# A change to a kernel

A Trainium2 kernel in raw Bass. Each change is traced through the code before it is run; then its result is given, and at the end why.

## The inputs

From the reference program:

~~~python
kernel_name = 'mk_macaron_d1_jaxref_r2_974712'
_drawn_inputs = setup_inputs
def setup_inputs(seed: int=0):
    np.random.seed(seed)
    _w = jnp.asarray
    def _L0_attn_setup():
        import jax, jax.numpy as jnp
        import numpy as np
        B, S, DIM, H = (2, 1024, 512, 16)
        D = DIM // H
        def _xavier(key, shape):
            a = float(np.sqrt(6.0 / (shape[0] + shape[1])))
            return jax.random.uniform(key, shape, minval=-a, maxval=a, dtype=jnp.float32)
        def _split_heads(t):
            b, s, _ = t.shape
            return t.reshape(b, s, H, D).transpose(0, 2, 1, 3).reshape(b * H, s, D)
        key = jax.random.key(seed)
        ks = jax.random.split(key, 8)
        x = jax.random.normal(ks[0], (B, S, DIM), dtype=jnp.float32)
        Wq = _xavier(ks[1], (DIM, DIM))
        Wk = _xavier(ks[2], (DIM, DIM))
        Wv = _xavier(ks[3], (DIM, DIM))
        Wo = _xavier(ks[4], (DIM, DIM))
        bq = jax.random.normal(ks[5], (DIM,), dtype=jnp.float32) * 0.02
        bk = jax.random.normal(ks[6], (DIM,), dtype=jnp.float32) * 0.02
        bv = jax.random.normal(ks[7], (DIM,), dtype=jnp.float32) * 0.02
        bo = jnp.zeros((DIM,), dtype=jnp.float32)
        return {'x': x, 'Wq': Wq, 'bq': bq, 'Wk': Wk, 'bk': bk, 'Wv': Wv, 'bv': bv, 'Wo': Wo, 'bo': bo}
    _L0_attn_in = _L0_attn_setup()
    def _L0_ffn_setup():
        import jax, jax.numpy as jnp
        import numpy as np
        B, S, D, E, H, K = (64, 1024, 512, 32, 2048, 8)
        key = jax.random.key(seed)
        k0, k1, k2, k3 = jax.random.split(key, 4)
        x = jax.random.normal(k0, (B, S, D), jnp.float32)
        gate_w = jax.random.normal(k1, (E, D), jnp.float32) * (1.0 / np.sqrt(D))
        gate_b = jnp.zeros((E,), jnp.float32)
        w1 = jax.random.normal(k2, (E, D + 1, H), jnp.float32) * (1.0 / np.sqrt(D + 1))
        w2 = jax.random.normal(k3, (E, H + 1, D), jnp.float32) * (1.0 / np.sqrt(H + 1))
        return {'x': x, 'gate_w': gate_w, 'gate_b': gate_b, 'w1': w1, 'w2': w2}
    _L0_ffn_in = _L0_ffn_setup()
    _d = {'L0_attn_x': _L0_attn_in['x'], 'L0_attn_Wq': _L0_attn_in['Wq'], 'L0_attn_bq': _L0_attn_in['bq'], 'L0_attn_Wk': _L0_attn_in['Wk'], 'L0_attn_bk': _L0_attn_in['bk'], 'L0_attn_Wv': _L0_attn_in['Wv'], 'L0_attn_bv': _L0_attn_in['bv'], 'L0_attn_Wo': _L0_attn_in['Wo'], 'L0_attn_bo': _L0_attn_in['bo'], 'L0_ffn_gate_w': _L0_ffn_in['gate_w'], 'L0_ffn_gate_b': _L0_ffn_in['gate_b'], 'L0_ffn_w1': _L0_ffn_in['w1'], 'L0_ffn_w2': _L0_ffn_in['w2']}
    _x0 = _d['L0_attn_x']
    _d['L0_attn_x'] = jax.random.normal(jax.random.fold_in(jax.random.key(seed), 1), (8, 1024, 512), dtype=_x0.dtype)
    del _x0
    return _d
def setup_inputs(seed=0):
    import zlib
    import numpy as np
    out = dict(_drawn_inputs(seed))
    spreads = {'L0_attn_bo': (0.0, 0.1), 'L0_ffn_gate_b': (0.0, 2.0)}
    factors = {'L0_attn_bq': 64.0, 'L0_attn_bk': 64.0, 'L0_attn_bv': 2.881}
    for name, (base, spread) in spreads.items():
        noise = np.random.default_rng([zlib.crc32(name.encode()), seed]).standard_normal(out[name].shape)
        drawn = base * np.exp(spread * noise) if base else spread * noise
        out[name] = jnp.asarray(drawn.astype(out[name].dtype))
    for name, factor in factors.items():
        out[name] = (out[name] * factor).astype(out[name].dtype)
    return out
~~~

## The kernel

This version passes the check below. Parts that the changes do not touch are left out, as marked.

~~~python
import concourse.bass as bass
from concourse import mybir
from contextlib import ExitStack
class Engine:
    def __init__(self, eng):
        self.eng, self.met = eng, {}
    def wait_ge(self, sem, value):
        if value > self.met.get(id(sem), 0):
            self.eng.wait_ge(sem, value)
            self.met[id(sem)] = value
    def dma_start(self, out, in_):
        return self.eng.dma_start(out, in_)
def macaron_block(nc, x, Wq, bq, Wk, bk, Wv, bv, Wo, bo, gate_w, gate_b, w1, w2, out):
    F = mybir.dt.float32
# ... lines 15 to 18 left out
    B, S, D, E, H = 8, 1024, 512, 32, 2048
    NT = B * S // 128
    LOWEST = -3.4028234663852886e38
    EPS = 1e-5
    xtd = nc.dram_tensor("xt_scratch", (B * S // 512, 128, 4, 512), F).ap()
# ... lines 24 to 26 left out
    xs = x.rearrange("b (c p) d -> (b c) p d", p=128)
# ... lines 28 to 31 left out
    with ctx:
# ... lines 33 to 37 left out
        ps = ctx.enter_context(nc.psum_tensor("ps", [128, 8, 512], F))
        def sem(name):
            return ctx.enter_context(nc.semaphore(name))
# ... lines 41 to 43 left out
            def take(self, n):
                self.at += n
                assert self.at <= CUT or self.at - n >= CUT
                return big[:, self.at - n:self.at] if self.at <= CUT else big2[:, self.at - n - CUT:self.at - CUT]
        SLOT = 4096
        w_at = 4 * SLOT
        xg_at = w_at + 3 * SLOT
        a = Area(xg_at + SLOT)
        m_at = a.at
        M = [a.take(2048).rearrange("p (h t) -> p h t", h=2) for _ in range(2)]
# ... lines 54 to 59 left out
        IDN, TRI = a.take(128), a.take(128)
        tri_at = a.at
        a.take(256)
        GT = a.take(128).rearrange("p (k e) -> p k e", k=4)
        BK, BO = a.take(512), a.take(512)
        sm_at = a.at
        SM = a.take(384)
        wo_at = a.at
        WO = a.take(2048).rearrange("p (k n) -> p k n", k=4)
        os_at = a.at
# ... lines 70 to 75 left out
        xs_at = a.at
        a.take(2048)
        oc_at = a.at
        a.take(2048)
        MT = a.take(256).rearrange("p (c e) -> p c e", c=8)
        assert a.at <= SIZE
        def at(p, n):
            t = Area(p)
            return t.take(n)
# ... lines 85 to 87 left out
        WTH = [halves(f"wth{m}", w_at + 2048 * m, 2048).rearrange("p (k n) -> p k n", k=4) for m in range(3)]
        WTL = [halves(f"wtl{m}", w_at + 6144 + 2048 * m, 2048).rearrange("p (k n) -> p k n", k=4) for m in range(3)]
# ... lines 90 to 94 left out
        KH, KL, ATH, ATL = (halves(f"s{i}", wo_at + 512 * i, 512) for i in range(4))
        UPTO, AFTER = (halves(f"tri{i}", tri_at + 128 * i, 128) for i in range(2))
# ... lines 97 to 103 stand in the diff
        MS = [s.take(1024) for _ in range(2)]
        X1 = [s.take(512) for _ in range(4)]
# ... lines 106 to 111 left out
        L = [at(xs_at, 1024), s.take(1024)]
# ... lines 113 to 116 left out
        KV = [n3.take(128) for _ in range(2)]
        XT3 = [n3.take(512).rearrange("p (k t) -> p k t", k=4) for _ in range(2)]
# ... lines 119 to 130 stand in the diff
        PICK, RANK = M[0][:, 0, :], M[0][:, 1, :]
        WT = [BK[:, 32 * i:32 * i + 32] for i in range(16)]
        ST6 = [SM[:, 8 * i:8 * i + 6] for i in range(4)]
        MV = [SM[:, 32 + 4 * i:34 + 4 * i] for i in range(4)]
        VE = [SM[:, 48 + i:49 + i] for i in range(4)]
        RS = [SM[:, 52 + i:53 + i] for i in range(4)]
        NHALF = SM[:, 56:57]
        GB = SM[:, 57:58]
        HALF = SM[:, 58:59]
        T8 = SM[:, 64:72]
        NMX = SM[:, 72:73]
        SUM = SM[:, 73:74]
        NM = [SM[:, 76 + i:77 + i] for i in range(2)]
# ... lines 144 to 151 stand in the diff
        SQ2 = [SM[:, 230 + i:231 + i] for i in range(2)]
        ROW0 = [SM[:, 232 + h:233 + h] for h in range(2)]
# ... lines 154 to 158 left out
        NG = NT // 4
        def sem(name):
            return ctx.enter_context(nc.semaphore(name))
# ... lines 162 to 168 stand in the diff
        d_mt, d_pick, d_fs = sem("d_mt"), sems("d_pick", 2), sem("d_fs")
# ... lines 170 to 178 stand in the diff
        s_used, s_hg, s_htT, s_ht, s_pt, s_sel, s_o = (sem(n) for n in (
            "s_used", "s_hg", "s_htT", "s_ht", "s_pt", "s_sel", "s_o"))
        s_wT, s_wth, s_wtl, s_bo, s_bo2, s_xsh, s_xsl, s_pu, s_pea, s_ped = (sem(n) for n in (
            "s_wT", "s_wth", "s_wtl", "s_bo", "s_bo2", "s_xsh", "s_xsl", "s_pu", "s_pea", "s_ped"))
        s_oc, s_ocT, s_och, s_ocl, s_ow, s_os = (sem(n) for n in (
            "s_oc", "s_ocT", "s_och", "s_ocl", "s_ow", "s_os"))
        s_c, s_x1, s_tk, s_tqv, s_x1sq, s_x1ve, s_x1rs, s_x1b = (sem(n) for n in (
# ... lines 186 to 192 left out
        s_op, s_x2, s_x2sq, s_x2ve, s_x2rs, s_x2n, s_g3T, s_xt3, s_lg3, s_L3, s_fin, s_fout = (
            sem(n) for n in ("s_op", "s_x2", "s_x2sq", "s_x2ve", "s_x2rs", "s_x2n", "s_g3T", "s_xt3", "s_lg3",
# ... lines 195 to 198 left out
        before = {}
        for g in range(8 * E):
# ... lines 201 to 210 stand in the diff
            return max(0, min((k - 1) // 4, NT // 4))
        def steps(k, first):
            return 8 + max(0, min((k - first) // 8 + 1, B))
        def quad(b):
# ... lines 215 to 225 stand in the diff
            for j in range(4):
                t = nc.tensor.transpose(ps[:, k, 128 * j:128 * j + 128], src[:, 128 * j:128 * j + 128], IDN[:, :])
            return t
        def tt(o, p, q, op):
            return nc.vector.tensor_tensor(o, p, q, op)
# ... lines 231 to 262 left out
        def keybias_pool(pool):
            pool.wait_ge(d_bias, 16 * 11)
            pool.wait_ge(s_rs4, NG)
            nc.gpsimd.tensor_tensor(BK, BK, BQ, ALU.add).then_inc(s_bk, 1)
        def consts_act(act):
            act.wait_ge(s_cst, 7)
            nc.scalar.copy(UPTO, TRI).then_inc(s_tri, 1)
# ... lines 270 to 322 stand in the diff
            act.wait_ge(s_mtok, e + 1)
            act.wait_ge(s_mend, e)
            nc.scalar.copy(PR3[e // 8], ps[:, k, :]).then_inc(s_pr3, 1)
        def merge_end_pe(pe, e, k):
            pe.wait_ge(s_pr3, e + 1)
            for j in range(4):
                t = nc.tensor.transpose(ps[:, k, 128 * j:128 * j + 128],
                                        PR3[e // 8].rearrange("p (c k) -> p k c", k=4)[:, j, :], IDN[:, :])
            t.then_inc(s_mend, 1)
        def merge_end_dve(dve, e, k):
            dve.wait_ge(s_mend, e + 1)
            if e >= 8:
                dve.wait_ge(s_used, 4 * E - 2)
            nc.vector.tensor_reduce(
                MG[:, :, 0:256].rearrange("p k (e b) -> p k e b", b=8)[:, :, :, e % 8],
# ... lines 338 to 363 stand in the diff
            for j in range(4):
# ... lines 365 to 478 stand in the diff
            if part < 2:
                src = w1[e, 0:512, :].rearrange("(p k) n -> p k n", k=4)[:, 2 * part:2 * part + 2, :]
                dst = ring[slot].rearrange("p (k n) -> p k n", k=2)
            else:
                src = w2[e, 0:2048, :].rearrange("(j c i) n -> c j (i n)", j=4, i=4)[:, 2 * part - 4:2 * part - 2, :]
                dst = ring[slot].rearrange("p (j n) -> p j n", j=2)
            if before[g] is not None:
                sp.wait_ge(s_used, before[g] + 1)
            sp.dma_start(dst, src).then_inc(d_ring[slot], 16)
# ... lines 488 to 493 left out
        def load_biases(sp):
            load_b1(sp)
            load_b2(sp)
            for t_, s_ in ((BQ, bq), (BK, bk), (BO, bo)):
                sp.dma_start(t_, s_.partition_broadcast(128)).then_inc(d_bias, 16)
            for g in range(4):
# ... lines 500 to 512 stand in the diff
        def store_mt(sp, b):
            sp.wait_ge(s_mt, 8 + b + 1)
            sp.dma_start(xmd[S * b:S * b + S, D:XW].rearrange("(c p) e -> p c e", p=128), MT).then_inc(d_mt, 16)
# ... lines 516 to 526 stand in the diff
                    if (g + ahead) // (4 * E) == p:
                        load_chunk(sp, g + ahead)
                if p == 0 and e % 2 == 1 and 2 <= e // 2 + 1 < NT // 4:
                    load_xg(sp, e // 2 + 1)
        def experts_pe(pe, p):
            pe.wait_ge(d_b1, 64 * p + 64)
            pe.wait_ge(s_mg, 8 * p + 8)
            for e in range(E):
# ... lines 535 to 539 left out
                for kt in range(4):
                    h = g + kt // 2
                    v = ring[slot_of(h)].rearrange("p (k n) -> p k n", k=2)
                    pe.wait_ge(d_ring[slot_of(h)], 16 * turn[h])
                    for j in range(4):
                        t = mm(ps[32 * j:32 * j + 32, 0, :], MG[:, kt, 8 * e:8 * e + 32],
                               v[:, kt % 2, 512 * j:512 * j + 512], False, kt == 3)
                    if kt % 2 == 1:
# ... lines 548 to 563 stand in the diff
                k = 4 + e // 4 % 2
                for j in range(4):
                    h = g + 2 + j // 2
                    v = ring[slot_of(h)].rearrange("p (j i n) -> p j i n", j=2, i=4)
                    pe.wait_ge(d_ring[slot_of(h)], 16 * turn[h])
                    for q in range(4):
                        t = mm(ps[32 * q:32 * q + 32, k, :], HT[e % 4][:, 128 * q + 32 * j:128 * q + 32 * j + 32],
                               v[:, j % 2, q, :], e % 4 == 0 and j == 0, e % 4 == 3 and j == 3)
# ... lines 572 to 582 stand in the diff
        def scatter_pe(pe, p, G):
            pe.wait_ge(s_selc, 17)
            pe.wait_ge(s_pt, 8 * p + G + 1)
            for half in range(2):
                off = 128 * half + 28 - 4 * G
                t = mm(ps[:, 6 + half, :], SEL[:, off:off + 128], PT[G % 2], G == 0, G == 7)
            t.then_inc(s_sel, 1)
        def experts_act(act, p):
            for e in range(E):
                x, G = E * p + e, e // 4
                act.wait_ge(s_used, 4 * x + 2)
                act.wait_ge(s_htT, x - 1)
# ... lines 595 to 668 stand in the diff
            h = t // 4
            act.wait_ge(d_xgl[h % 2], 16 * (h // 2 + 1))
            act.wait_ge(s_pu, 3 * t - 3)
            nc.scalar.copy(XTH[t % 2], XG[h % 2][:, :, 128 * (t % 4):128 * (t % 4) + 128]).then_inc(s_xsh, 1)
# ... lines 673 to 678 left out
        def ahead_pe(pe, t):
            if t == 0:
                pe.wait_ge(s_bo2, 1)
            pe.wait_ge(s_xsl, t + 1)
            for u in range(3):
                q = 3 * t + u
                o = q - 2
                if o >= 0:
                    if o % 3 < 2:
                        pe.wait_ge(s_pea, o // 3 * 2 + o % 3 + 1)
                    else:
                        pe.wait_ge(s_ped, o // 3 + 1)
                for j in range(4):
                    mm(ps[:, 2 + q % 2, :], XTH[t % 2][:, j, :], WTH[u][:, j, :], j == 0, False)
                    mm(ps[:, 2 + q % 2, :], XTH[t % 2][:, j, :], WTL[u][:, j, :], False, False)
                    t_ = mm(ps[:, 2 + q % 2, :], XTL[t % 2][:, j, :], WTH[u][:, j, :], False, j == 3)
                t_.then_inc(s_pu, 1)
# ... lines 696 to 699 left out
        def ahead_act(act, t):
            if t + 1 < NT:
                split_act(act, t + 1)
            if t:
                store_act(act, t - 1)
            act.wait_ge(d_pst[t % 2], 16 * (t // 2))
            for u in range(2):
                q = 3 * t + u
                act.wait_ge(s_pu, q + 1)
                nc.scalar.activation(PST[t % 2][:, u, :], ps[:, 2 + q % 2, :], ACT.Identity,
                                     scale=STD[:, t:t + 1]).then_inc(s_pea, 1)
        def ahead_dve(dve, t):
            if t + 1 < NT:
                split_dve(dve, t + 1)
            q = 3 * t + 2
            dve.wait_ge(s_pu, q + 1)
            dve.wait_ge(d_pst[t % 2], 16 * (t // 2))
            nc.vector.tensor_scalar(PST[t % 2][:, 2, :], ps[:, 2 + q % 2, :], STD[:, t:t + 1], None,
                                    ALU.mult).then_inc(s_ped, 1)
# ... lines 719 to 764 left out
        def attention_sp(sp):
# ... lines 766 to 818 left out
            sp.wait_ge(d_x2[0], 32 * (NT // 2))
# ... lines 820 to 826 stand in the diff
            load_b2(sp)
            sp.wait_ge(d_mt, 16 * B)
        def attention_pe(pe):
            def bank1(k):
                pe.wait_ge(s_L3, 4 * groups(k))
                pe.wait_ge(s_mt, steps(k, 12))
                pe.wait_ge(s_pr3, steps(k, 14))
                pe.wait_ge(s_mg, steps(k, 15))
# ... lines 835 to 950 left out
        def attention_act(act):
# ... lines 952 to 958 left out
            for n in range(-2, NT + 8):
# ... lines 960 to 997 left out
                if nxt:
                    nc.scalar.activation(PB[m % 4][:, 2, :], PB[m % 4][:, 2, :], ACT.Identity,
                                         scale=RS[m % 2]).then_inc(s_v, 1)
                if n >= 12 and c == 4:
                    merge_transpose_act(act, 8 + (n - 12) // 8, 1)
                if 0 <= n - 1 < NT:
# ... lines 1004 to 1006 left out
                    nc.scalar.activation(ps[:, 0, :], X2, ACT.Square, bias=SX2[t % 2], scale=-float(D),
                                         accum_out=SQ2[t % 2]).then_inc(s_x2sq, 1)
                if n >= 14 and c == 6:
                    merge_tokens_act(act, 8 + (n - 14) // 8, 1)
                if n >= 5 and n % 4 == 1 and n - 2 < NT:
# ... lines 1012 to 1018 stand in the diff
                                             ACT.Identity, bias=GB[32 * j:32 * j + 32, :]).then_inc(s_L3, 1)
                if live:
                    act.wait_ge(s_av, n + 1)
                    act.wait_ge(s_atl, n)
                    nc.scalar.copy(AT, ps[:, 3, :]).then_inc(s_at, 1)
                    act.wait_ge(s_at, n + 1)
                    act.wait_ge(s_op, n)
                    nc.scalar.copy(ATH, AT).then_inc(s_ath, 1)
# ... lines 1027 to 1283 left out
~~~

## The check

Each version is built for the chip and then run in the instruction-level simulator with its race detector on. The run must end, and the outputs must be finite and agree with the reference within bounds. A version can fail by a data race, a semaphore race, a deadlock, NaN or inf, wrong values, a read of memory that it has not written, or a refusal by the build. The simulator fills memory that was never written with NaN and refuses most reads of bytes that still belong to an earlier tile.

## Change 1, to the kernel above

~~~diff
--- before.py
+++ after.py
@@ -97,7 +97,7 @@
         XG = [at(xg_at + 2048 * i, 2048).rearrange("p (k t) -> p k t", k=4) for i in range(2)]
         pst_at = os_at + 1024
         PST = [at(pst_at + 1536 * i, 1536).rearrange("p (u n) -> p u n", u=3) for i in range(2)]
-        WST = [at(p, 2048).rearrange("p (k n) -> p k n", k=4) for p in (oc_at, pst_at)]
+        WST = [at(p, 2048).rearrange("p (k n) -> p k n", k=4) for p in (os_at, os_at + 2048)]
         OC = HG
         OW = [at(hid_at + 1024 + 512 * i, 512) for i in range(6)]
         s = Area(0)
@@ -119,12 +119,16 @@
         XT3 += XT3A
         assert n3.at <= oc_at + 2048
         PR = B1
+        WB = (2, 3, 6, 7)
         g1 = Area(oc_at)
         GW = g1.take(512)[0:32, :]
         PR3 = [g1.take(512), B2]
         BQ = g1.take(512)
+        MT2 = [MT, g1.take(256).rearrange("p (c e) -> p c e", c=8)]
+        LE = at(xs_at + 1024, 1024)
         XT4 = [at(p, 2048).rearrange("p (k t) -> p k t", k=4) for p in (wo_at, hid_at, ht_at)]
-        XLA = [at(p, 2048).rearrange("p (t d) -> p t d", t=4) for p in (*range(w_at, m_at, 2048), os_at, os_at + 2048)]
+        XLA = [at(p, 2048).rearrange("p (t d) -> p t d", t=4) for p in (
+            xg_at, xg_at + 2048, *range(w_at, xg_at, 2048), os_at, os_at + 2048, *range(2 * SLOT, w_at, 2048))]
         NX4 = len(XLA)
         TILES = [[XLA[n // 4][:, n % 4, :] for n in range(4 * NX4)], XN3]
         XS = [at(wo_at + XW * i, XW) for i in range(11)] + [at(xs_at + XW * i, XW) for i in range(5)]
@@ -144,8 +148,9 @@
         RSUM = SM[:, 74:75]
         DEN = SM[:, 80:96]
         RDEN = SM[:, 96:112]
-        MVG = [SM[:, 112 + 8 * i:120 + 8 * i].rearrange("p (t m) -> p t m", m=2) for i in range(2)]
-        VEG, RSG, NMG = ([SM[:, p + 4 * i:p + 4 + 4 * i] for i in range(2)] for p in (128, 136, 144))
+        MVG = [SM[:, 256 + 8 * i:264 + 8 * i].rearrange("p (t m) -> p t m", m=2) for i in range(4)]
+        VEG, RSG = ([SM[:, p + 4 * i:p + 4 + 4 * i] for i in range(4)] for p in (288, 304))
+        NMG = [SM[:, 320 + i:321 + i] for i in range(4)]
         STD = SM[:, 160:224]
         BVT = SM[:, 224:228]
         SX2 = [SM[:, 228 + i:229 + i] for i in range(2)]
@@ -162,7 +167,7 @@
         def sems(name, n):
             return [sem(f"{name}{i}") for i in range(n)]
         d_gw, d_bias, d_b1, d_b2 = (sem(n) for n in ("d_gw", "d_bias", "d_b1", "d_b2"))
-        d_xg, d_ring, d_wst = sems("d_xg", NX4), sems("d_ring", 8), sems("d_wst", 2)
+        d_xg, d_ring, d_wst = sems("d_xg", 7), sems("d_ring", 8), sems("d_wst", 2)
         d_xts, d_xgl, d_pst = sems("d_xts", 3), sems("d_xgl", 2), sems("d_pst", 2)
         d_os, d_ms, d_pb = sems("d_os", 2), sems("d_ms", 2), sems("d_pb", 4)
         d_x1, d_x2 = sems("d_x1", 4), sems("d_x2", 2)
@@ -170,9 +175,9 @@
         s_rank, s_cnt, s_own, s_twt = (sem(n) for n in ("s_rank", "s_cnt", "s_own", "s_twt"))
         s_cst, s_selc, s_tri, s_gwT, s_gt, s_bk, s_ht0 = (sem(n) for n in (
             "s_cst", "s_selc", "s_tri", "s_gwT", "s_gt", "s_bk", "s_ht0"))
-        s_bst4, s_bag4, s_ve4, s_std, s_rs4, s_nm4, s_norm, s_tp4, s_xt4a, s_xt4d, s_lg4, s_L4 = (sem(n) for n in (
-            "s_bst4", "s_bag4", "s_ve4", "s_std", "s_rs4", "s_nm4", "s_norm", "s_tp4", "s_xt4a", "s_xt4d", "s_lg4",
-            "s_L4"))
+        d_x0 = sems("d_x0", 3)
+        s_bst4, s_bag4, s_ve4, s_std, s_rs4, s_nm4, s_nma, s_nmp, s_tp4, s_xt4, s_lg4, s_L4 = (sem(n) for n in (
+            "s_bst4", "s_bag4", "s_ve4", "s_std", "s_rs4", "s_nm4", "s_nma", "s_nmp", "s_tp4", "s_xt4", "s_lg4", "s_L4"))
         s_top, s_exp, s_rsum, s_wt, s_mtr, s_mt, s_mtok, s_pr3, s_mend, s_mg = (
             sem(n) for n in ("s_top", "s_exp", "s_rsum", "s_wt", "s_mtr", "s_mt", "s_mtok",
                              "s_pr3", "s_mend", "s_mg"))
@@ -201,10 +206,9 @@
             before[g] = max((h for h in range(g) if slot_of(h) == slot_of(g)), default=None)
             turns[slot_of(g)] += 1
             turn[g] = turns[slot_of(g)]
-        def xt4_on_dve(n):
-            g, j = n // 4, n % 4
-            return j == 3 or (j == 1 and g % 2 == 0)
-        on_dve = [sum(xt4_on_dve(m) for m in range(n)) for n in range(NT + 1)]
+        ROUNDS = [(0, 2), (2, 4), (4, 6), (6, 7), (7, 8)]
+        NR = len(ROUNDS)
+        round_of = {b: r for r, (lo, hi) in enumerate(ROUNDS) for b in range(lo, hi)}
         def kvs(n):
             return 7 * (n // 8) + min(n % 8, 7)
         def groups(k):
@@ -215,11 +219,14 @@
             return slice(32 * (b % 4), 32 * (b % 4) + 32)
         def h4(t):
             return t.rearrange("p (g n) -> p g n", g=4)
-        def batch(g, after):
-            b = (g - after) // 2
-            return [b] if (g - after) % 2 == 0 and 0 <= b < B else []
+        def ended(g, after):
+            return [r for r, (lo, hi) in enumerate(ROUNDS) if 2 * hi - 1 + after == g]
+        def first(g, after):
+            return [ROUNDS[r][0] for r in ended(g, after)]
+        def second(g, after):
+            return [ROUNDS[r][1] - 1 for r in ended(g, after) if ROUNDS[r][1] - ROUNDS[r][0] == 2]
         def load_done(g):
-            return d_xg[g % NX4], 16 * (g // NX4 + 1)
+            return d_xg[g % 7], 16 * (g // 7 + 1)
         def mm(o, l, r, start, stop):
             return nc.tensor.matmul(o, l, r, start=start, stop=stop, skip_group_check=True)
         def transpose4(k, src):
@@ -270,53 +277,82 @@
             nc.scalar.activation(AFTER, TRI, ACT.Identity, scale=-1.0, bias=1.0).then_inc(s_tri, 1)
         def topk_max(dve, e):
             R_ = quad(e % 8)
-            if e < 8:
-                dve.wait_ge(s_L4, 2 * e + 2)
-            else:
-                dve.wait_ge(s_L3, 8 * (e - 8) + 8)
-            nc.vector.max(T8[R_, :], L[e // 8][R_, :]).then_inc(s_top, 1)
+            dve.wait_ge(s_L3, 8 * (e - 8) + 8)
+            nc.vector.max(T8[R_, :], L[1][R_, :]).then_inc(s_top, 1)
         def topk_replace(dve, e):
-            R_, b, m = quad(e % 8), e % 8, e // 8
-            dve.wait_ge(s_top, 4 * e + 1)
-            nc.vector.match_replace(M[m][R_, b // 4, :], T8[R_, :], L[e // 8][R_, :], LOWEST).then_inc(s_top, 1)
+            R_, b = quad(e % 8), e % 8
+            dve.wait_ge(s_top, 4 * (NR + b) + 1)
+            nc.vector.match_replace(M[1][R_, b // 4, :], T8[R_, :], L[1][R_, :], LOWEST).then_inc(s_top, 1)
             nc.vector.tensor_scalar(NMX[R_, :], T8[R_, 0:1], -1.0, None, ALU.mult).then_inc(s_top, 1)
         def topk_mask(dve, e):
-            R_, b, m = quad(e % 8), e % 8, e // 8
-            W = M[m][R_, b // 4, :]
-            dve.wait_ge(s_top, 4 * e + 2)
-            tt(W, L[e // 8][R_, :], W, ALU.not_equal).then_inc(s_top, 1)
+            R_, b = quad(e % 8), e % 8
+            W = M[1][R_, b // 4, :]
+            dve.wait_ge(s_top, 4 * (NR + b) + 2)
+            tt(W, L[1][R_, :], W, ALU.not_equal).then_inc(s_top, 1)
         def topk_exp(act, e):
             R_ = quad(e % 8)
-            act.wait_ge(s_top, 4 * e + 4)
-            nc.scalar.activation(L[e // 8][R_, :], L[e // 8][R_, :], ACT.Exp, bias=NMX[R_, :], accum_out=SUM[R_, :]).then_inc(s_exp, 1)
+            act.wait_ge(s_top, 4 * (NR + e - 8) + 4)
+            nc.scalar.activation(L[1][R_, :], L[1][R_, :], ACT.Exp, bias=NMX[R_, :], accum_out=SUM[R_, :]).then_inc(s_exp, 1)
         def topk_weights(dve, e):
-            R_, b, m = quad(e % 8), e % 8, e // 8
-            W = M[m][R_, b // 4, :]
-            dve.wait_ge(s_exp, e + 1)
+            R_, b = quad(e % 8), e % 8
+            W = M[1][R_, b // 4, :]
+            dve.wait_ge(s_exp, NR + b + 1)
             nc.vector.reciprocal(RSUM[R_, :], SUM[R_, :]).then_inc(s_rsum, 1)
-            dve.wait_ge(s_rsum, e + 1)
-            nc.vector.scalar_tensor_tensor(out=W, in0=L[e // 8][R_, :], scalar=RSUM[R_, :], in1=W, op0=ALU.mult,
+            dve.wait_ge(s_rsum, NR + b + 1)
+            nc.vector.scalar_tensor_tensor(out=W, in0=L[1][R_, :], scalar=RSUM[R_, :], in1=W, op0=ALU.mult,
                                            op1=ALU.mult).then_inc(s_wt, 1)
-        def merge_transpose_pe(pe, e, k):
+        def rows(r):
+            lo, hi = ROUNDS[r]
+            return slice(32 * (lo % 4), 32 * (lo % 4) + 32 * (hi - lo)), lo // 4
+        def round_dve(dve, r):
+            R_, half = rows(r)
+            W = M[0][R_, half, :]
+            dve.wait_ge(s_L4, 8 * ROUNDS[r][1])
+            nc.vector.max(T8[R_, :], L[0][R_, :]).then_inc(s_top, 1)
+            dve.wait_ge(s_top, 4 * r + 1)
+            nc.vector.tensor_scalar(NMX[R_, :], T8[R_, 0:1], -1.0, None, ALU.mult).then_inc(s_top, 1)
+            nc.vector.match_replace(W, T8[R_, :], L[0][R_, :], LOWEST).then_inc(s_top, 1)
+            dve.wait_ge(s_top, 4 * r + 3)
+            tt(W, L[0][R_, :], W, ALU.not_equal).then_inc(s_top, 1)
+        def round_act(act, r):
+            R_, half = rows(r)
+            act.wait_ge(s_top, 4 * r + 2)
+            act.wait_ge(s_wt, r - 1)
+            nc.scalar.activation(LE[R_, :], L[0][R_, :], ACT.Exp, bias=NMX[R_, :], accum_out=SUM[R_, :]).then_inc(s_exp, 1)
+        def round_weights(dve, r):
+            R_, half = rows(r)
+            W = M[0][R_, half, :]
+            dve.wait_ge(s_exp, r + 1)
+            nc.vector.reciprocal(RSUM[R_, :], SUM[R_, :]).then_inc(s_rsum, 1)
+            dve.wait_ge(s_rsum, r + 1)
+            dve.wait_ge(s_top, 4 * r + 4)
+            nc.vector.scalar_tensor_tensor(out=W, in0=LE[R_, :], scalar=RSUM[R_, :], in1=W, op0=ALU.mult,
+                                           op1=ALU.mult).then_inc(s_wt, 1)
+        def merge_transpose_pe(pe, e, k, off=0):
             b, m = e % 8, e // 8
             q = 32 * (b % 4)
-            pe.wait_ge(s_wt, e + 1)
+            if m:
+                pe.wait_ge(s_wt, NR + b + 1)
+            else:
+                pe.wait_ge(s_wt, round_of[b] + 1)
             for c in range(8):
-                t = nc.tensor.transpose(ps[:, k, 32 * c:32 * c + 32],
+                t = nc.tensor.transpose(ps[:, k, off + 32 * c:off + 32 * c + 32],
                                         M[m][q:q + 32, b // 4, 128 * c:128 * c + 128], IDN[q:q + 32, q:q + 32])
             t.then_inc(s_mtr, 1)
-        def merge_transpose_act(act, e, k):
+        def merge_transpose_act(act, e, k, off=0):
             act.wait_ge(s_mtr, e + 1)
-            act.wait_ge(s_mtok, e)
+            act.wait_ge(s_mtok, e if e >= 8 else e - 1)
             if e > 8:
                 act.wait_ge(d_mt, 16 * (e - 8))
-            nc.scalar.copy(MT, ps[:, k, 0:256].rearrange("p (c e) -> p c e", c=8)).then_inc(s_mt, 1)
+            nc.scalar.copy(MT if e >= 8 else MT2[e % 2],
+                           ps[:, k, off:off + 256].rearrange("p (c e) -> p c e", c=8)).then_inc(s_mt, 1)
         def merge_tokens_pe(pe, e, k):
             b, m = e % 8, e // 8
+            W = MT if m else MT2[e % 2]
             pe.wait_ge(s_mt, e + 1)
             for h in range(2):
                 for c in range(4):
-                    t = mm(ps[32 * c:32 * c + 32, k, :], MT[:, 4 * h + c, :],
+                    t = mm(ps[32 * c:32 * c + 32, k, :], W[:, 4 * h + c, :],
                            TILES[m][(8 * b + 4 * h + c) % len(TILES[m])], h == 0, h == 1)
             t.then_inc(s_mtok, 1)
         def merge_tokens_act(act, e, k):
@@ -338,26 +374,45 @@
                 ps[:, k, :].rearrange("p (k q e) -> p k e q", k=4, q=4), AX.X, ALU.add).then_inc(s_mg, 1)
         def gate_sp(sp):
             sp.dma_start(GW, gate_w).then_inc(d_gw, 16)
+            for j in range(4):
+                sp.dma_start(XLA[0][:, j, :], xs[j]).then_inc(d_x0[j] if j < 3 else d_xg[0], 16)
+            def load_x(g):
+                sp.dma_start(XLA[g % NX4], xs[4 * g:4 * g + 4].rearrange("t p d -> p t d")).then_inc(d_xg[g % 7], 16)
+            for g in range(1, 4):
+                load_x(g)
             for r in range(4):
                 sp.dma_start(GB[32 * r:32 * r + 32, :], gate_b.rearrange("(e a) -> e a", a=1)).then_inc(d_bias, 16)
-            def load_x(g):
-                sp.dma_start(XLA[g % NX4], xs[4 * g:4 * g + 4].rearrange("t p d -> p t d")).then_inc(d_xg[g % NX4], 16)
-            for g in range(NX4):
+            for g in range(4, 7):
                 load_x(g)
-                if g == 3:
+            for g in range(NG):
+                sp.wait_ge(s_xt4, 4 * g + 4)
+                sp.dma_start(xtd[g], XT4[g % 3]).then_inc(d_xts[g % 3], 16)
+                if g + 7 < NX4:
+                    load_x(g + 7)
+                if g + 7 in (NX4, NX4 + 1):
+                    sp.wait_ge(s_mtok, 1)
+                    load_x(g + 7)
+                if g == 9:
                     load_biases(sp)
-            for g in range(NG + 1):
-                if 0 <= g < NG:
-                    sp.wait_ge(s_xt4a, 4 * g + 4 - on_dve[4 * g + 4])
-                    sp.wait_ge(s_xt4d, on_dve[4 * g + 4])
-                    sp.dma_start(xtd[g], XT4[g % 3]).then_inc(d_xts[g % 3], 16)
-                for b in batch(g, 5):
-                    for n in (2 * b + NX4, 2 * b + 1 + NX4):
-                        if n < NG:
-                            sp.wait_ge(s_mtok, b + 1)
-                            load_x(n)
-                if 1 <= g <= 4:
-                    load_chunk(sp, g - 1)
+                if g in (10, 12):
+                    load_chunk(sp, (g - 10) // 2)
+        def transposes_pe(pe, g):
+            for j in (3, 0, 1, 2):
+                n = 4 * g + j
+                if j == 3:
+                    pe.wait_ge(s_nma, g + 1)
+                else:
+                    pe.wait_ge(s_nmp, 3 * g + j + 1)
+                pe.wait_ge(s_xt4, 4 * g - 3 + (3, 0, 1, 2).index(j))
+                transpose4(j, XLA[g % NX4][:, j, :]).then_inc(s_tp4, 1)
+        def logits_pe(pe, h):
+            pe.wait_ge(s_xt4, 4 * h + 4)
+            pe.wait_ge(s_L4, 4 * h)
+            for k in range(4):
+                for j in range(4):
+                    t = mm(ps[32 * j:32 * j + 32, 4, 0:128], GT[:, k, :], XT4[h % 3][:, k, 128 * j:128 * j + 128],
+                           k == 0, k == 3)
+            t.then_inc(s_lg4, 1)
         def gate_pe(pe):
             pe.wait_ge(d_gw, 16)
             pe.wait_ge(s_cst, 7)
@@ -365,114 +420,131 @@
                 t = nc.tensor.transpose(ps[:, 0, 32 * j:32 * j + 32], GW[:, 128 * j:128 * j + 128], IDN[0:32, 0:32])
             t.then_inc(s_gwT, 1)
             pe.wait_ge(s_gt, 1)
-            for g in range(-2, NG + 5):
-                for b in batch(g, 6):
+            for g in range(NG):
+                for b in second(g, 6) + first(g, 5):
                     pe.wait_ge(s_mg, b)
                     merge_end_pe(pe, b, 7)
-                if 0 <= g < NG:
-                    for j in range(4):
-                        n = 4 * g + j
-                        pe.wait_ge(s_norm, n + 1)
-                        if n >= 4:
-                            if xt4_on_dve(n - 4):
-                                pe.wait_ge(s_xt4d, on_dve[n - 3])
-                            else:
-                                pe.wait_ge(s_xt4a, n - 3 - on_dve[n - 3])
-                        transpose4(n % 4, XLA[g % NX4][:, j, :]).then_inc(s_tp4, 1)
-                if 0 <= g - 1 < NG:
-                    h = g - 1
-                    q = 32 * (h // 2 % 4)
-                    pe.wait_ge(s_xt4a, 4 * h + 4 - on_dve[4 * h + 4])
-                    pe.wait_ge(s_xt4d, on_dve[4 * h + 4])
-                    pe.wait_ge(s_L4, h)
-                    for j in range(4):
-                        t = mm(ps[q:q + 32, 4, :], GT[:, j, :], XT4[h % 3][:, j, :], j == 0, j == 3)
-                    t.then_inc(s_lg4, 1)
-                for b in batch(g, 4):
-                    pe.wait_ge(s_mt, b)
-                    merge_transpose_pe(pe, b, 5)
-                for b in batch(g, 5):
+                for b in first(g, 4) + second(g, 4):
+                    pe.wait_ge(s_mt, b - 1)
+                    merge_transpose_pe(pe, b, 5, 256 * (b % 2))
+                transposes_pe(pe, g)
+                if g:
+                    logits_pe(pe, g - 1)
+                for b in first(g, 4) + second(g, 5):
                     pe.wait_ge(s_pr3, b)
                     merge_tokens_pe(pe, b, 6)
+            logits_pe(pe, NG - 1)
+            merge_end_pe(pe, 4, 7)
+            pe.wait_ge(s_pr3, 5)
+            merge_tokens_pe(pe, 5, 6)
+            pe.wait_ge(s_mt, 5)
+            merge_transpose_pe(pe, 6, 5, 0)
+            merge_end_pe(pe, 5, 0)
+            merge_tokens_pe(pe, 6, 6)
+            weights_pe(pe, 0, 1)
+            pe.wait_ge(s_mt, 6)
+            merge_transpose_pe(pe, 7, 5, 256)
+            weights_pe(pe, 1, 2)
+            pe.wait_ge(s_pr3, 7)
+            merge_tokens_pe(pe, 7, 6)
+            merge_end_pe(pe, 6, 1)
+            pe.wait_ge(s_mg, 5)
+            merge_end_pe(pe, 7, 7)
+        def logits_act(act, h):
+            b, i = h // 2, h % 2
+            q = 32 * (b % 4)
+            act.wait_ge(s_lg4, h + 1)
+            act.wait_ge(d_bias, 64)
+            if b >= 4:
+                act.wait_ge(s_wt, round_of[b - 4] + 1)
+            for j in range(4):
+                at_ = 512 * i + 128 * j
+                nc.scalar.activation(L[0][q:q + 32, at_:at_ + 128], ps[32 * j:32 * j + 32, 4, 0:128], ACT.Identity,
+                                     bias=GB[32 * j:32 * j + 32, :]).then_inc(s_L4, 1)
+        def normalise_act(act, h):
+            act.wait_ge(s_nm4, h + 1)
+            nc.scalar.activation(XLA[h % NX4][:, 3, :], XLA[h % NX4][:, 3, :], ACT.Identity, bias=NMG[h % 4],
+                                 scale=RSG[h % 4][:, 3:4]).then_inc(s_nma, 1)
         def gate_act(act):
             act.wait_ge(s_gwT, 1)
             nc.scalar.copy(GT, ps[:, 0, 0:128].rearrange("p (k e) -> p k e", k=4)).then_inc(s_gt, 1)
-            for g in range(-2, NG + 5):
-                for j in range(4):
-                    n = 4 * g + j
-                    if 0 <= g < NG and not xt4_on_dve(n):
-                        act.wait_ge(s_tp4, n + 1)
-                        act.wait_ge(s_lg4, g - 2)
-                        act.wait_ge(d_xts[g % 3], 16 * (g // 3))
-                        nc.scalar.copy(XT4[g % 3][:, :, 128 * j:128 * j + 128],
-                                       ps[:, n % 4, :].rearrange("p (k t) -> p k t", k=4)).then_inc(s_xt4a, 1)
-                    if 0 <= g + 1 < NG:
-                        h = g + 1
-                        act.wait_ge(s_nm4, h + 1)
-                        nc.scalar.activation(XLA[h % NX4][:, j, :], XLA[h % NX4][:, j, :], ACT.Identity,
-                                             bias=NMG[h % 2][:, j:j + 1],
-                                             scale=RSG[h % 2][:, j:j + 1]).then_inc(s_norm, 1)
-                if 0 <= g - 1 < NG:
-                    h = g - 1
-                    b, i = h // 2, h % 2
-                    q = 32 * (b % 4)
-                    act.wait_ge(s_lg4, h + 1)
-                    act.wait_ge(d_bias, 16 * 11)
-                    act.wait_ge(s_wt, b - 3)
-                    nc.scalar.activation(L[0][q:q + 32, 512 * i:512 * i + 512], ps[q:q + 32, 4, :], ACT.Identity,
-                                         bias=GB[q:q + 32, :]).then_inc(s_L4, 1)
-                for b in batch(g, 4):
-                    merge_transpose_act(act, b, 5)
-                for b in batch(g, 5):
+            normalise_act(act, 0)
+            for g in range(NG):
+                for i, j in enumerate((3, 0, 1, 2)):
+                    act.wait_ge(s_tp4, 4 * g + i + 1)
+                    act.wait_ge(s_lg4, g - 2)
+                    act.wait_ge(d_xts[g % 3], 16 * (g // 3))
+                    nc.scalar.copy(XT4[g % 3][:, :, 128 * j:128 * j + 128],
+                                   ps[:, j, :].rearrange("p (k t) -> p k t", k=4)).then_inc(s_xt4, 1)
+                    if i == 0 and g + 1 < NG:
+                        normalise_act(act, g + 1)
+                    if i == 1:
+                        for b in first(g, 4) + second(g, 4):
+                            merge_transpose_act(act, b, 5, 256 * (b % 2))
+                        for r in ended(g, 3):
+                            round_act(act, r)
+                if g:
+                    logits_act(act, g - 1)
+                for b in first(g, 4) + second(g, 5):
                     merge_tokens_act(act, b, 6)
-                for b in batch(g, 3):
-                    topk_exp(act, b)
+            logits_act(act, NG - 1)
+            merge_tokens_act(act, 5, 6)
+            round_act(act, 3)
+            merge_transpose_act(act, 6, 5, 0)
+            round_act(act, 4)
+            merge_tokens_act(act, 6, 6)
+            weights_act(act, 0, 1)
+            merge_transpose_act(act, 7, 5, 256)
+            weights_act(act, 1, 2)
+            merge_tokens_act(act, 7, 6)
         def gate_dve(dve):
-            for g in range(-2, NG + 5):
-                if 0 <= g + 1 < NG:
-                    h = g + 1
-                    dve.wait_ge(s_rs4, h + 1)
-                    dve.wait_ge(s_norm, 4 * h - 4)
-                    nc.vector.scalar_tensor_tensor(out=NMG[h % 2], in0=MVG[h % 2][:, :, 0], scalar=-1.0,
-                                                   in1=RSG[h % 2], op0=ALU.mult, op1=ALU.mult).then_inc(s_nm4, 1)
-                if g + 2 < NG:
-                    h = g + 2
-                    dve.wait_ge(*load_done(h))
+            for g in range(-2, NG):
+                h = g + 2
+                if h < NG:
                     for j in range(4):
+                        if h == 0 and j < 3:
+                            dve.wait_ge(d_x0[j], 16)
+                        else:
+                            dve.wait_ge(*load_done(h))
                         dve.wait_ge(s_bag4, 4 * h + j - 3)
                         nc.vector.bn_stats(ST6[j], XLA[h % NX4][:, j, :]).then_inc(s_bst4, 1)
+                    dve.wait_ge(s_nmp, 3 * h - 9)
+                    dve.wait_ge(s_nm4, h - 3)
                     for j in range(4):
                         dve.wait_ge(s_bst4, 4 * h + j + 1)
-                        nc.vector.bn_aggr(MVG[h % 2][:, j, :], ST6[j]).then_inc(s_bag4, 1)
+                        nc.vector.bn_aggr(MVG[h % 4][:, j, :], ST6[j]).then_inc(s_bag4, 1)
                     dve.wait_ge(s_bag4, 4 * h + 4)
-                    nc.vector.tensor_scalar(VEG[h % 2], MVG[h % 2][:, :, 1], EPS, None, ALU.add).then_inc(s_ve4, 1)
-                for b in batch(g, 4):
-                    topk_weights(dve, b)
-                for b in batch(g, 6):
+                    dve.wait_ge(s_std, h - 3)
+                    nc.vector.tensor_scalar(VEG[h % 4], MVG[h % 4][:, :, 1], EPS, None, ALU.add).then_inc(s_ve4, 1)
+                for r in ended(g, 3):
+                    round_weights(dve, r)
+                for b in first(g, 5) + second(g, 6):
                     merge_end_dve(dve, b, 7)
-                for j in range(4):
-                    n = 4 * g + j
-                    if 0 <= g < NG and xt4_on_dve(n):
-                        dve.wait_ge(s_tp4, n + 1)
-                        dve.wait_ge(s_lg4, g - 2)
-                        dve.wait_ge(d_xts[g % 3], 16 * (g // 3))
-                        nc.vector.tensor_copy(XT4[g % 3][:, :, 128 * j:128 * j + 128],
-                                              ps[:, n % 4, :].rearrange("p (k t) -> p k t", k=4)).then_inc(s_xt4d, 1)
-                for b in batch(g, 3):
-                    topk_max(dve, b)
-                    topk_replace(dve, b)
-                    topk_mask(dve, b)
+                for r in ended(g, 2):
+                    round_dve(dve, r)
+            round_weights(dve, 3)
+            round_dve(dve, 4)
+            merge_end_dve(dve, 4, 7)
+            merge_end_dve(dve, 5, 0)
+            round_weights(dve, 4)
+            weights_dve(dve, 0, 1)
+            merge_end_dve(dve, 6, 1)
+            weights_dve(dve, 1, 2)
+            merge_end_dve(dve, 7, 7)
         def gate_pool(pool):
             pool.wait_ge(s_cst, 7)
             for g in range(NG):
+                X, MV_, RS_ = XLA[g % NX4], MVG[g % 4], RSG[g % 4]
                 pool.wait_ge(s_ve4, g + 1)
-                pool.wait_ge(s_rs4, g)
-                pool.wait_ge(s_nm4, g - 1)
-                pool.wait_ge(s_norm, 4 * g - 4)
-                nc.gpsimd.tensor_tensor(STD[:, 4 * g:4 * g + 4], VEG[g % 2], HALF.broadcast_to([128, 4]),
-                                        ALU.pow).then_inc(s_std, 1)
-                pool.wait_ge(s_std, g + 1)
-                nc.gpsimd.tensor_tensor(RSG[g % 2], VEG[g % 2], NHALF.broadcast_to([128, 4]), ALU.pow).then_inc(s_rs4, 1)
+                pool.wait_ge(s_nma, g - 3)
+                nc.gpsimd.tensor_tensor(RS_, VEG[g % 4], NHALF.broadcast_to([128, 4]), ALU.pow).then_inc(s_rs4, 1)
+                pool.wait_ge(s_rs4, g + 1)
+                nc.gpsimd.tensor_scalar(NMG[g % 4], MV_[:, 3, 0:1], RS_[:, 3:4], -1.0, ALU.mult,
+                                        ALU.mult).then_inc(s_nm4, 1)
+                for j in range(3):
+                    nc.gpsimd.tensor_scalar(X[:, j, :], X[:, j, :], MV_[:, j, 0:1], RS_[:, j:j + 1], ALU.subtract,
+                                            ALU.mult).then_inc(s_nmp, 1)
+                nc.gpsimd.tensor_tensor(STD[:, 4 * g:4 * g + 4], VEG[g % 4], RS_, ALU.mult).then_inc(s_std, 1)
         def load_chunk(sp, g):
             e, part = (g // 4) % E, g % 4
             slot = slot_of(g)
@@ -500,13 +572,12 @@
                 sp.dma_start(BVT[:, g:g + 1], bv[128 * g:128 * g + 128].rearrange("(p a) -> p a", a=1)).then_inc(d_bias, 16)
         def load_weight(sp, m):
             if m < 2:
-                sp.wait_ge(s_mg, 8)
-                sp.wait_ge(s_bk, 1)
+                sp.wait_ge(s_mtok, 5)
             else:
                 sp.wait_ge(s_wT, 4 * m - 4)
             sp.dma_start(WST[m % 2], (Wq, Wk, Wv, Wo)[m].rearrange("(o p) i -> p o i", p=128)).then_inc(d_wst[m % 2], 16)
         def load_xg(sp, h):
-            sp.wait_ge(s_mtok, 4)
+            sp.wait_ge(s_mtok, 8)
             sp.wait_ge(s_xsl, 4 * h - 4)
             sp.wait_ge(d_xts[h % 3], 16 * (h // 3 + 1))
             sp.dma_start(XG[h % 2], xtd[h]).then_inc(d_xgl[h % 2], 16)
@@ -516,11 +587,15 @@
         def experts_sp(sp, p):
             if p == 0:
                 load_weight(sp, 0)
+                sp.wait_ge(s_mtok, 6)
+                load_chunk(sp, 2)
+                sp.wait_ge(s_mtok, 7)
+                load_chunk(sp, 3)
                 load_weight(sp, 1)
+                load_weight(sp, 2)
                 load_xg(sp, 0)
+                load_weight(sp, 3)
                 load_xg(sp, 1)
-                load_weight(sp, 2)
-                load_weight(sp, 3)
             for e in range(E):
                 for g in range(4 * E * p + 4 * e, 4 * E * p + 4 * e + 4):
                     ahead = 8 if p else 4
@@ -548,16 +623,21 @@
                         t.then_inc(s_used, 1)
                 if e % 4 == 0 and e:
                     scatter_pe(pe, p, e // 4 - 1)
+                if p == 0 and e == 0:
+                    weights_pe(pe, 2, 8)
                 if p == 0 and e:
-                    ahead_pe(pe, 2 * e - 2)
+                    ahead_pe(pe, 2 * e - 1)
                 pe.wait_ge(s_hg, x + 1)
                 pe.wait_ge(s_ht, x)
                 for q in range(4):
                     t = nc.tensor.transpose(ps[:, 1, 128 * q:128 * q + 128],
                                             HG[e % 2].rearrange("p (c t) -> p t c", t=4)[:, q, :], IDN[:, :])
                 t.then_inc(s_htT, 1)
+                if p == 0 and e == 0:
+                    weights_pe(pe, 8, 16)
+                    bias_pe(pe)
                 if p == 0 and e:
-                    ahead_pe(pe, 2 * e - 1)
+                    ahead_pe(pe, 2 * e)
                 if e % 4 == 0:
                     pe.wait_ge(s_pt, x // 4 - 1)
                 pe.wait_ge(s_ht, x + 1)
@@ -572,11 +652,9 @@
                     if j % 2 == 1:
                         t.then_inc(s_used, 1)
                 if p == 0 and e == 0:
-                    weights_pe(pe)
+                    ahead_pe(pe, 0)
                 if p == 1 and 1 <= e < 3:
                     rank_pe(pe, e - 1)
-            if p == 0:
-                ahead_pe(pe, NT - 2)
             scatter_pe(pe, p, 7)
             if p == 0:
                 ahead_pe(pe, NT - 1)
@@ -595,74 +673,83 @@
                 act.wait_ge(d_xts[1], 16 * 5)
                 nc.scalar.activation(HG[e % 2], ps[:, 0, :], ACT.Gelu).then_inc(s_hg, 1)
                 if p == 0 and e == 0:
-                    weights_act(act)
+                    weights_act(act, 2, 16)
                     split_act(act, 0)
+                    ahead_act(act, 0)
                 if p == 0 and e:
-                    ahead_act(act, 2 * e - 2)
                     ahead_act(act, 2 * e - 1)
+                    ahead_act(act, 2 * e)
                 if e % 4 == 3:
                     act.wait_ge(s_used, 4 * x + 4)
                     act.wait_ge(s_sel, 8 * p + G - 1)
                     nc.scalar.copy(PT[G % 2], ps[:, 4 + G % 2, :]).then_inc(s_pt, 1)
             if p == 0:
-                ahead_act(act, NT - 2)
                 ahead_act(act, NT - 1)
                 store_act(act, NT - 1)
         def experts_dve(dve, p):
             dve.wait_ge(s_ht0, 4 * p + 4)
             for e in range(E):
                 x = E * p + e
+                if p == 0 and e == 0:
+                    weights_dve(dve, 2, 8)
                 if p == 0 and e:
-                    ahead_dve(dve, 2 * e - 2)
+                    ahead_dve(dve, 2 * e - 1)
                 dve.wait_ge(s_htT, x + 1)
                 dve.wait_ge(s_used, 4 * x - 12)
                 nc.vector.tensor_copy(
                     HT[e % 4].rearrange("p (k c) -> p k c", c=32)[:, :, 8 * (e % 4):8 * (e % 4) + 8],
                     ps[:, 1, :].rearrange("p (k c) -> p k c", c=32)[:, :, 0:8]).then_inc(s_ht, 1)
                 if p == 0 and e == 0:
-                    weights_dve(dve)
+                    weights_dve(dve, 8, 12)
+                    bias_dve(dve)
                     split_dve(dve, 0)
+                    ahead_dve(dve, 0)
                 if p == 0 and e:
-                    ahead_dve(dve, 2 * e - 1)
+                    ahead_dve(dve, 2 * e)
                 if p == 1 and 1 <= e < 3:
                     rank_dve(dve, e - 1)
                 if p == 1 and e < 2:
                     pick_dve(dve, e)
                 if p == 1 and e >= 16:
                     weight_dve(dve, e - 16)
-            if p == 0:
-                ahead_dve(dve, NT - 2)
             dve.wait_ge(s_sel, 8 * p + 8)
             dve.wait_ge(d_b2, 64 * p + 64)
             for h in range(2):
                 tt(O[:, h, :], ps[:, 6 + h, :], B2, ALU.add).then_inc(s_o, 1)
-        def weights_pe(pe):
-            for m in range(4):
+        def weights_pe(pe, lo, hi):
+            for u in range(lo, hi):
+                m, kt = u // 4, u % 4
                 pe.wait_ge(d_wst[m % 2], 16 * (m // 2 + 1))
-                for kt in range(4):
-                    u = 4 * m + kt
-                    pe.wait_ge(s_wth, u - 1)
-                    pe.wait_ge(s_wtl, min(u - 1, 12))
-                    for o in range(4):
-                        t = nc.tensor.transpose(ps[:, 2 + u % 2, 128 * o:128 * o + 128],
-                                                WST[m % 2][:, o, 128 * kt:128 * kt + 128], IDN[:, :])
-                    t.then_inc(s_wT, 1)
+                if u == 2:
+                    pe.wait_ge(s_pr3, 8)
+                if u == 3:
+                    pe.wait_ge(s_mg, 8)
+                pe.wait_ge(s_wth, u - 3)
+                pe.wait_ge(s_wtl, min(u - 3, 12))
+                for o in range(4):
+                    t = nc.tensor.transpose(ps[:, WB[u % 4], 128 * o:128 * o + 128],
+                                            WST[m % 2][:, o, 128 * kt:128 * kt + 128], IDN[:, :])
+                t.then_inc(s_wT, 1)
+        def bias_pe(pe):
             pe.wait_ge(s_wth, 16)
             pe.wait_ge(d_bias, 16 * 11)
             for g in range(4):
                 t = mm(ps[:, 2, :], BVT[:, g:g + 1].broadcast_to([128, 128]), WO[:, g, :], g == 0, g == 3)
             t.then_inc(s_bo, 1)
-        def weights_act(act):
-            act.wait_ge(d_xts[0], 16 * 6)
-            for u in range(16):
+        def weights_act(act, lo, hi):
+            for u in range(lo, hi):
                 m, kt = u // 4, u % 4
                 act.wait_ge(s_wT, u + 1)
-                nc.scalar.copy(WTH[m][:, kt, :] if m < 3 else WO[:, kt, :], ps[:, 2 + u % 2, :]).then_inc(s_wth, 1)
-        def weights_dve(dve):
-            for u in range(12):
+                act.wait_ge(s_mtok, 4)
+                if u == 12:
+                    act.wait_ge(d_xts[0], 16 * 6)
+                nc.scalar.copy(WTH[m][:, kt, :] if m < 3 else WO[:, kt, :], ps[:, WB[u % 4], :]).then_inc(s_wth, 1)
+        def weights_dve(dve, lo, hi):
+            for u in range(lo, hi):
                 m, kt = u // 4, u % 4
                 dve.wait_ge(s_wth, u + 1)
-                tt(WTL[m][:, kt, :], ps[:, 2 + u % 2, :], WTH[m][:, kt, :].bitcast(F), ALU.subtract).then_inc(s_wtl, 1)
+                tt(WTL[m][:, kt, :], ps[:, WB[u % 4], :], WTH[m][:, kt, :].bitcast(F), ALU.subtract).then_inc(s_wtl, 1)
+        def bias_dve(dve):
             dve.wait_ge(s_bo, 1)
             tt(BO, ps[:, 2, :], BO, ALU.add).then_inc(s_bo2, 1)
         def split_act(act, t):
@@ -820,7 +907,7 @@
             sp.wait_ge(d_x2[1], 32 * (NT // 2))
             load_chunk(sp, 4 * E + 6)
             sp.wait_ge(s_lg3, NT // 4)
-            sp.wait_ge(s_wt, 16)
+            sp.wait_ge(s_wt, NR + 8)
             load_chunk(sp, 4 * E + 7)
             store_mt(sp, 7)
             sp.wait_ge(s_mg, 16)
@@ -1012,7 +1099,7 @@
                     t = n - 2
                     q = 32 * (t // 8 % 4)
                     act.wait_ge(s_lg3, t // 4 + 1)
-                    act.wait_ge(s_wt, 8 + t // 8 - 3)
+                    act.wait_ge(s_wt, NR + t // 8 - 3)
                     for j in range(4):
                         at_ = 128 * ((t - 3 + j) % 8)
                         nc.scalar.activation(L[1][q:q + 32, at_:at_ + 128], ps[32 * j:32 * j + 32, 1, 0:128],
~~~

### Trace

**Step 1. Hunks, in order.**
- `WST` moves from `(oc_at, pst_at)` to `(os_at, os_at + 2048)`.
- `WB = (2, 3, 6, 7)`, `MT2`, `LE` and a 14-entry `XLA` appear. The last four entries lie in ring slots 2 and 3.
- The statistics go four deep, at SM 256..323.
- `d_xg` has 7 semaphores and `d_x0` has 3. `s_norm`, `s_xt4a`, `s_xt4d` give way to `s_nma`, `s_nmp`, `s_xt4`.
- `ROUNDS` replaces per-batch top-k in the gate, and `NR` = 5.
- The gate routines are rewritten on all queues. Pool normalises tiles 0..2, ACT tile 3.
- Weight transposes split into ranges over four banks and start in the gate.
- `ahead_*` moves one tile earlier. Later `s_wt` constants become `NR`-based.

**Step 2. XLA lifetimes.** NG is 16, and group g uses `XLA[g % 14]`. Groups 0,1 sit at `xg_at`, 2..7 at `w_at`, 8,9 at `os_at`, 10,11 at 8192..12287, 12,13 at 12288..16383, and 14,15 reuse entries 0,1. `TILES[0]` has 56 tiles, so batch 7 has indices 56..63, giving 0..7, which is right. Who overwrites each?
- Groups 14,15: `sp.wait_ge(s_mtok, 1)`, batch 0 consumed.
- WTH/WTL over batches 1..3: `act.wait_ge(s_mtok, 4)`, and DVE follows through `s_wth`.
- WST over batch 4: `s_mtok, 5`. Chunk 2 over batch 5: 6. Chunk 3 over batch 6: 7. XG over batch 7: 8.

PE issues tokens 0 (g=7), 1 (8), 2 (11), 3 (12), 4 (15), then 5, 6, 7. The counts therefore name the right batches.

**Step 3. Load semaphores.** Group 0 puts three tiles on `d_x0` and one on `d_xg[0]`, so `load_done(0)` = 16, `load_done(7)` = 32 and `load_done(14)` = 48. Load g+7 follows `s_xt4 >= 4g+4`, so no two loads share a semaphore in flight. `d_bias` wait 64: four GB loads come first. The next come at g=9 after `s_xt4` 40, and ACT passed the 64 wait at g=1. No early fill.

**Step 4. Statistics ring.** For h, MVG slot h%4 was last read by Pool in group h-4. `s_nmp >= 3h-9` and `s_nm4 >= h-3` cover that, and `s_std >= h-3` covers VEG. RSG and NMG, read by ACT, are covered by `pool.wait_ge(s_nma, g - 3)`. The Pool read of `RS_` after its pow waits `s_rs4, g + 1`. `STD = VEG*RS_` is ve^0.5. `NMG` is mean * rs * -1, right for tile 3. All operands are SBUF, legal for Pool. SM is 384 wide and 323 is the top index. Lines 154 to 158 are left out, so another user of 256..323 cannot be excluded from print.

**Step 5. Transposes and XT4.** PE and ACT both go 3,0,1,2. The PE wait `4g-3+i` is exactly the copy of the same bank in group g-1. XT4 reuse is held by `s_lg4 >= g-2` and `d_xts`. Logits write bank 4 after `s_L4 >= 4h`. Each quadrant starts its own group at k=0, and quadrants are independent by the Trainium skill's PSUM page. Output columns 512i+128j match the token order.

**Step 6. Rounds.** Rows/half: r0 0..63/0, r1 64..127/0, r2 0..63/1, r3 64..95/1, r4 96..127/1. `s_top` per round: max 1, NMX 2, replace 3, mask 4; the waits agree. LE rows: r2 needs r0 done, and `s_wt >= r-1` = 1 gives it; r3 gets 2, r4 gets 3. L[0] rewriting for b=4,5 waits `s_wt` 1, for b=6,7 waits 2, and `round_weights` waits `4r+4`, so all readers are finished. NMX rewriting in r2 (DVE g=13) follows the `s_exp` wait at g=6. Later thresholds start at 20 for `s_top` and 5 for `s_exp` and `s_wt`, consistent with `NR + b`.

**Step 7. Bank 5 with two batches.** At g=7 PE writes offset 0, then 256, without waiting for a copy. Can ACT read offset 0 meanwhile, a bank conflict? ACT copies only at `i == 1`, after `s_tp4 >= 30`, and those transposes are behind both merges on PE, whose matmuls complete in program order. At g=11 batch 2 waits only `s_mt` 1, yet tokens 1 at g=8 already waited 2. At the tail, transpose 6 follows tokens 5 (`s_mt` 6) and transpose 7 follows tokens 6 (`s_mt` 7). No conflict. MT2 reuse: `s_mtok >= e-1` is batch e-2.

**Step 8. Bank 7 at `merge_end_pe(pe, 4, 7)`.** No `s_mg` 4 wait stands in front. Is DVE's read of batch 3 finished? It is at DVE g=13. PE's `merge_transpose_pe(4)` at g=15 waited `s_wt` 3, incremented at DVE g=14. VectorE is strict FIFO and counted increments come in order, so the read is behind PE. Batch 7 waits `s_mg` 5. Banks 0 and 1 for batches 5 and 6 are free after `s_xt4` 64.

**Step 9. Tail deadlock walk.** PE: end 4, tokens 5, transpose 6 (`s_wt` 4). DVE `round_weights(3)` needs exp 4. ACT runs it after tokens_act 5 (`s_mtok` 6, `s_mend` 5), both already produced. Next come end 5 (`s_pr3` 6) and tokens 6 (`s_mt` 7). `round_act(4)` needs `s_top` 18, which DVE gives before its merge ends. Weight 0 needs load 0 (`s_mtok` 5). Transpose 7 needs `s_wt` 5: DVE passes ends 4 and 5, then weights(4). Weight 1, tokens 7 and ends 6 and 7 follow, in matching order on ACT; DVE takes end 6 before weight 1, which PE's tokens 7 and ends 6 and 7 do not wait for. It advances.

**Step 10. Weight pipeline.** Bank reuse at u-4 is covered by `s_wth, u - 3` and `s_wtl, min(u - 3, 12)`. Banks 6 and 7 first wait `s_pr3` 8 and `s_mg` 8. `WO` waits `d_xts[0]` 96 at u=12; six stores match. u=6 needs DVE, which runs `weights_dve(2, 8)` before its `s_htT` wait. SP's load 2 waits `s_wT` 4, load 3 waits 8, and WST[1] was loaded before. PST overlaps WST, but its first write waits `s_pu`, after all PE transposes.

**Step 11. `ahead` shift.** e=31 runs 61 and 62, then 63 on PE and ACT. DVE's 63 was not in `experts_dve` before either; its call is in left-out lines. `load_xg(h)` is issued at e=2h-1, and split 4h is first needed at e=2h through ahead 4h-1. PE's e=2h-1 needs only split 4h-1, so there is no cycle.

**Step 12. Dropped `s_bk` wait.** WST left `oc_at`, so BQ and PR3 are no longer overwritten by it. Later users of that area are in left-out lines.

**Step 13. Weighing.** No printed line fails. The riskiest access is PE's bank 5 write at offset 256 beside ACT's copy, closed by `act.wait_ge(s_tp4, 4 * g + i + 1)` before the copy. Residual risk is in unseen users of SM 256..323, of `oc_at`, or of the `s_L4` count. The forecast is a pass.

Verdict before the run: it passes the check (chance of passing: 75 in 100).

### Result

The version failed with a data race.

~~~text
PsumBankConflict: PSUM bank conflict (core 0): PE WRITE(ps) and the earlier PE WRITE(ps) both use PSUM bank 5, partitions 0-31, and nothing orders them: the earlier instruction is PE instruction #220 and engine PE is only synchronized with PE instructions through #188. PSUM collision: two Tensor Engine matmuls from different row tiles (stationary operands at SBUF partitions 0 and 32, tiling mode 32x128) write the same PSUM bank quadrant (partitions 0-127 and 0-127) without ordering. The PE array runs different row tiles of one tiling mode concurrently; on trn2 this is NRT error 1004 (PSUM_COLLISION) at 4 or more fp32 columns per matmul and silently wrong sums at 1-2 columns.
Prior Instruction I-9819 :  PE Matmult out=[dt.float32@ps_set+2784:[[4096, 128], [1, 32]]] in=[dt.float32@big2_set+2048:[[18768, 32], [1, 32]], dt.float32@big_set+33664:[[38272, 32], [1, 128]]] start_tensor_calc=True stop_tensor_calc=True is_transpose=True tile_size=(32, 128) tile_position=(0, 0)  update:S[s_mtr]++1
Current Instruction I-9820 :  PE Matmult out=[dt.float32@ps_set+2816:[[4096, 128], [1, 32]]] in=[dt.float32@big2_set+602656:[[18768, 32], [1, 32]], dt.float32@big_set+1257472:[[38272, 32], [1, 128]]] start_tensor_calc=True stop_tensor_calc=True is_transpose=True tile_size=(32, 128) tile_position=(32, 0) 
~~~

## Trying a fix

The earlier write, PE #220 (I-9819), starts at 2784 = 5*512 + 32*7. It is batch 0's last transpose in `merge_transpose_pe` and carries `s_mtr`. I-9820 starts at 2816 = 5*512 + 256, so it is batch 1's first, from partition 32. At g=7 `first(g, 4) + second(g, 4)` issues both, with only `s_mt` >= 0 and `s_wt` 1 between them. Each batch is a different row tile, and two row tiles may not write one bank quadrant concurrently. Disjoint columns do not help, nor does queue order, on which step 7 relied. The added `off`, putting two batches in bank 5, set it off. Batches 2, 3 and 4, 5 repeat it at g=11 and g=15. A completion wait on the previous batch, placed inside the routine, covers every pair and keeps the packing.

~~~diff
--- before.py
+++ after.py
@@ -336,4 +336,5 @@
             else:
                 pe.wait_ge(s_wt, round_of[b] + 1)
+            pe.wait_ge(s_mtr, e)
             for c in range(8):
                 t = nc.tensor.transpose(ps[:, k, off + 32 * c:off + 32 * c + 32],
~~~

Batch e now starts after the e-th increment of `s_mtr`, carried by batch e-1's last transpose. The eight transposes inside one batch share a row tile, so they need no wait. The awaited increment always stands earlier in PE's own queue, so no cycle can arise, and the merges from e = 8 on only gain a wait already due. The remaining risk is a second fault behind this one, in the tail or in left-out users of the moved areas. Chance of passing: 80 in 100.

The patched version passed the check.

The run confirms that the completion wait removes the conflict; the patched version was not run on a chip. The patch cures the fault: batch 1's transposes now wait for the increment on batch 0's last one, and the pairs at g=11 and g=15 are covered too. It gives up only the concurrent run of two batches' transposes; both halves of bank 5 stay in use. For batches 2, 4, 6 and 7 the wait repeats an order that earlier `s_mt` waits gave. PE's calls for the merges from e = 8 on are in left-out lines, so what the try says of their order cannot be checked from the print.

## Why change 1 failed

The message gives the deciding rule, and the Trainium skill's PSUM page agrees: different row tiles may not write one bank and quadrant together. Each transpose writes 32 fp32 columns, above the threshold of 4 for error 1004, so a chip would be harmed too, on that rule (not run). Before the change, one batch per use of bank 5 and `pe.wait_ge(s_mt, b)` kept the batches apart.

The trace in hindsight. The forecast was wrong. Step 7 reached the exact place: "At g=7 PE writes offset 0, then 256, without waiting for a copy". It tested only ACT's read against PE's write and closed with "No conflict", leaning on matmuls completing in program order. Completion in order does not keep two row tiles from running together; the Trainium skill's TensorE page shows such matmuls starting about 4 ns apart.

Step 13 named this bank 5 write as riskiest but weighed it against the wrong partner. The `s_tp4` 30 argument of step 7, which does keep ACT's copy behind both merges, and the bank 7 argument of step 8 hold, and the patched version still relies on both.

To carry over. When a change lets two transposes or matmuls with fewer than 128 contraction rows share a PSUM bank, compare the start partitions of their stationary operands. If these put the two in different row tiles of one tiling mode and the written quadrants overlap, find a semaphore wait or an explicit drain between the two that really proves completion, since TensorE queue order is not enough.
